# A change to a kernel

A Trainium2 kernel in raw Bass. Each change is traced through the code before it is run; then its result is given, and at the end why.

## The inputs

From the reference program:

~~~python
kernel_name = 'mk_vit_tower_cls_d1_tok_img768_r4_e5889c'
~~~

The reference program's inputs, by name, type and shape:

~~~text
x: float32 [32, 3, 128, 128]
cls_tok: float32 [1, 1, 192]
L0_tok_W_proj: float32 [192, 768]
L0_tok_b_proj: float32 [192]
L0_attn_W_Q: float32 [12, 192, 64]
L0_attn_b_Q: float32 [12, 64]
L0_attn_W_K: float32 [12, 192, 64]
L0_attn_b_K: float32 [12, 64]
L0_attn_W_V: float32 [12, 192, 64]
L0_attn_b_V: float32 [12, 64]
L0_attn_W_O: float32 [12, 64, 192]
L0_attn_b_O: float32 [192]
L0_ffn_gate_weight: float32 [8, 192]
L0_ffn_gate_bias: float32 [8]
L0_ffn_w1: float32 [8, 128, 192]
L0_ffn_w2: float32 [8, 192, 128]
L0_ffn_w3: float32 [8, 128, 192]
L0_ffn_sw1: float32 [128, 192]
L0_ffn_sw2: float32 [192, 128]
L0_ffn_sw3: float32 [128, 192]
~~~

## The kernel

This version passes the check below. Parts that the changes do not touch are left out, as marked.

~~~python
from contextlib import ExitStack
import concourse.bass as bass
from concourse import mybir
F32 = mybir.dt.float32
F32R = mybir.dt.float32r
ALU = mybir.AluOpType
ACT = mybir.ActivationFunctionType
AX_X = mybir.AxisListType.X
P = 128
HUGE = 3.0e38
IGNORE = -100000.0
LN_EPS = 1e-05
SUM_EPS = 1e-06
class Signal:
    def __init__(self, sem, per_group, before=0):
        self.sem, self.per_group, self.before = sem, per_group, before
    def at(self, g, n):
        return g * self.per_group + (self.before + n)
def vit_tower(nc, xt, w_proj, w_qkv, w_o, w_gate, w_ffn, w_2, b_heads, b_tokens, cls_rows, out):
    NG, _, KC, TG = xt.shape
    D = w_proj.shape[2]
    DR = D - P
    HP = w_o.shape[1]
    DH = 64
    HD = HP * P
    NE = w_2.shape[1]
    NR = NE - 1
    NQ = DH
    NK = NQ + 1
    IMG = TG // NQ
    NT = TG // P
    SC = 2 * NK
    NH2 = HP // 2
    VR = 64
    CB = HP
    NGRP = 4
    assert D == P + DR and DR == 64 and TG == 512 and NQ == 64
    with ExitStack() as ctx:
        def sb(name, shape, dt=F32):
            return ctx.enter_context(nc.sbuf_tensor(name, shape, dt))
        def over(base, first, name, shape, dt=F32):
            return nc.alloc_sbuf_tensor_at(name, shape, dt, offset=base + 4 * first)
        def sem(name):
            return ctx.enter_context(nc.semaphore(name))
        bank = [ctx.enter_context(nc.psum_tensor(f"bank{i}", [P, 512], F32)) for i in range(8)]
# ... lines 46 to 55 left out
        NW = w_qkv.shape[2]
        qkv_a = sb("qkv_a", [P, 2, NW], F32R)
        qkv_d = sb("qkv_d", [P, 2, NW], F32R)
        NF = w_ffn.shape[2]
        ffn_a = sb("ffn_a", [P, 2, NF], F32R)
        ffn_d = sb("ffn_d", [P, 2, NF], F32R)
        gate_a = sb("gate_a", [P, 2, NR], F32R)
        gate_d = sb("gate_d", [P, 2, NR], F32R)
# ... lines 64 to 75 left out
        xg = sb("xg", [P, KC, TG])
# ... lines 77 to 123 left out
        c_kv = pn[0:1].rearrange("p b n c -> p (b n c)")
        c_ffn = xg[0:1].rearrange("p c t -> p (c t)")[:, 0:NF]
        c_raw = c_ffn.rearrange("p (e a n) -> p e a n", a=2, n=P)
        c_hid = sb("c_hid", [P, 2, NE], F32R)
        c_cw = sb("c_cw", [1, NR])
        c_out = sb("c_out", [1, D])
        WT = NW // 3
# ... lines 131 to 144 left out
        f_hi, f_lo = sem("f_hi"), sem("f_lo")
        c_pe, c_act, c_dve, c_pool = sem("c_pe"), sem("c_act"), sem("c_dve"), sem("c_pool")
        tok_done = Signal(sem("tok_done"), NT)
        h0_done = Signal(sem("h0_done"), NT)
# ... lines 149 to 154 left out
        NQKV = 2 * HP + 2 * NT
# ... lines 156 to 179 left out
        NGS = 23
# ... lines 181 to 197 left out
        A_, D_ = slice(0, P), slice(P, D)
        RW = 384
        EARLY = 4
        def expert(c):
            return NR if c == 0 else c - 1
        def spread_after(c):
            return {EARLY: (1, 2, 3), EARLY + 1: (4, 5)}.get(c, (c,) if c > EARLY else ())
        def weighed_after(c):
            return {EARLY: (1, 2), EARLY + 1: (3, 4), EARLY + 2: (5, 6)}.get(c, (c,) if c > EARLY else ())
        def spread_bank(c):
            return bank[(0, 1, 3)[c % 3]]
        def split_products(a_hi, a_lo, d, w_a, w_d, cols):
            return [(a_hi, w_a[:, 0, cols]), (a_hi, w_a[:, 1, cols]), (a_lo, w_a[:, 0, cols]),
                    (d, w_d[:, 0, cols]), (d, w_d[:, 1, cols])]
        def qkv_third(i):
            n = (i + 1) % 3
            return slice(n * WT, (n + 1) * WT)
        def wait_apart(eng, semaphore, value):
            eng.wait_ge(semaphore, value)
            eng.sem_inc(waited, 1)
        def y_bank(t):
            return bank[(2, 3, 0, 1)[t]]
        def qkv_place(n):
            if n < 2 * HP:
                return bank[(6, 7, 4, 5)[n % 4]], n - 4 if n >= 4 else None
            banks = (0, 1, 0, 1, 0, 1, 1, 1)
            m = n - 2 * HP
            before = [i for i in range(m) if banks[i] == banks[m]]
            return bank[banks[m]], 2 * HP + before[-1] if before else None
        def projected(t):
            return bank[(0, 2, 3, 4)[t]]
        def embedded(t, first=False):
            return bank[4 + t] if first else bank[(1, 5, 6, 7)[t]]
        def class_place(n):
            return ((bank[1], None), (bank[5], None), (bank[1], 0), (bank[6], None), (bank[7], None),
                    (bank[5], 1))[n]
        block = ctx.enter_context(nc.Block())
        @block.sync
        def _(sp):
            def third(i, w, c):
                sp.dma_start(stage[:, i, :, :], w[:, :, c]).then_inc(d_raw[i], 16)
            def first(i):
                c = slice(2 * i, 2 * i + 2)
                sp.dma_start(wproj[:, c, :], w_proj[:, c, :]).then_inc(d_first[i], 16)
                sp.dma_start(xg[:, c, :], xt[0][:, c, :]).then_inc(d_first[i], 16)
            sp.dma_start(crows[:], cls_rows).then_inc(d_cls, 16)
            first(0)
            third(0, w_qkv, qkv_third(0))
            third(1, w_qkv, qkv_third(1))
            first(1)
            third(2, w_qkv, qkv_third(2))
            first(2)
            sp.dma_start(btok[:], b_tokens.to_broadcast([P, D + NR])).then_inc(d_small, 16)
            sp.dma_start(bheads[:], b_heads).then_inc(d_small, 16)
            sp.dma_start(wo_raw[:, :, 1, :], w_o).then_inc(d_wo, 16)
            for i in range(3):
                sp.wait_ge(w_hi, 2 * (i + 1))
                sp.wait_ge(w_lo, 2 * (i + 1))
                third(i, w_ffn, slice(i * WT, (i + 1) * WT))
            sp.dma_start(gate_raw[:], w_gate).then_inc(d_gate, 16)
            sp.dma_start(w2_raw[:, :, 1, :], w_2).then_inc(d_w2, 16)
            sp.wait_ge(tok_done.sem, tok_done.at(0, NT))
            sp.dma_start(xg[:], xt[1]).then_inc(x_loaded, 16)
            def store_group(g, t0=0, t1=NT):
                sp.wait_ge(y_kept.sem, y_kept.at(g, 2 * t1))
                for i in range(2):
                    dst = out[bass.ds(g * IMG + 2 * t0, 2 * (t1 - t0)), 1:1 + NQ, :].rearrange(
                        "(t i) q n -> i q t n", i=2)[i]
                    sp.dma_start(dst, h1[i * NQ:(i + 1) * NQ, t0:t1, :]).then_inc(stored, 16)
            with sp.Fori(0, NG - 2) as g:
                sp.wait_ge(tok_done.sem, tok_done.at(g + 1, NT))
                sp.dma_start(xg[:], xt[bass.ds(g + 2, 1)].rearrange("a p c t -> (a p) c t")
                             ).then_inc(x_loaded, 16)
                store_group(g)
            store_group(NG - 2)
            sp.wait_ge(c_dve, 18)
            sp.dma_start(out[:, 0, :].rearrange("(a b) n -> a b n", a=1),
                         c_out[:].unsqueeze(1).to_broadcast([1, NG * IMG, D])).then_inc(stored, 16)
            store_group(NG - 1, 0, 2)
            store_group(NG - 1, 2, 4)
            sp.wait_ge(stored, 32 + NG * 32 + 32 + 16)
        @block.gpsimd
        def _(pool):
            steps = [0]
            def step(ins):
                ins.then_inc(pool_step, 1)
                steps[0] += 1
                pool.wait_ge(pool_step, steps[0])
# ... lines 286 to 305 left out
            def rstd(var, done):
                nc.gpsimd.tensor_tensor(var, var, power[0:var.shape[0], 0:var.shape[1]], ALU.pow
                                        ).then_inc(done, 1)
# ... lines 309 to 330 left out
            def hidden_low(g, c):
                pool.wait_ge(f_up.sem, f_up.at(g, c + 1))
                e = expert(c)
                nc.gpsimd.tensor_tensor(hid_lo[:, e, :], hid[:, e, :], hid_hi[:, e, :].bitcast(F32),
                                        ALU.subtract).then_inc(f_low.sem, 1)
# ... lines 336 to 349 left out
            def rstd2_of(g):
                pool.wait_ge(ln2.sem, ln2.at(g, 7))
                rstd(mv2[:, 0:3, 1], rstd2.sem)
                pool.wait_ge(ln2.sem, ln2.at(g, 10))
                rstd(mv2[:, 3:NT, 1], rstd2.sem)
# ... lines 355 to 365 left out
            rstd2_of(NG - 1)
            pool.wait_ge(c_act, 14)
            nc.gpsimd.tensor_tensor(c_raw[:, :, 0, :], c_raw[:, :, 0, :], c_raw[:, :, 1, :], ALU.mult
                                    ).then_inc(c_pool, 1)
# ... lines 370 to 377 left out
        def _(pe):
            def embed(g, tiles):
                if tiles[0] == 0:
                    pe.wait_ge(x_loaded, g * 16)
                for t in tiles:
                    for c in range(KC):
                        mm = pe.matmul(embedded(t)[:, 0:D], xg[:, c, t * P:(t + 1) * P], wproj[:, c, :],
                                       start=(c == 0), stop=(c == KC - 1))
                    mm.then_inc(tok_done.sem, 1)
            def embed_first(i):
                pe.wait_ge(d_first[i], 32)
                for c in (2 * i, 2 * i + 1):
                    for t in range(NT):
                        mm = pe.matmul(embedded(t, first=True)[:, 0:D], xg[:, c, t * P:(t + 1) * P], wproj[:, c, :],
                                       start=(c == 0), stop=(c == KC - 1))
                        if c == KC - 1:
                            mm.then_inc(tok_done.sem, 1)
            def turn(g, normal, turned, to_a, to_d):
                for t in range(NT):
                    pe.wait_ge(normal.sem, normal.at(g, t + 1))
                    a = pe.transpose(to_a[:, t * P:(t + 1) * P], xn[:, t, 0:P], ident[:])
                    if t == NT - 1:
                        a.then_inc(turned.sem, 1)
                    d = pe.transpose(to_d[0:DR, t * P:(t + 1) * P], xn[:, t, P:D], ident[:])
                d.then_inc(turned.sem, 1)
            def wait_tokens(g, part, hi, lo):
                if part == 0:
                    pe.wait_ge(hi.sem, hi.at(g, 1))
                else:
                    pe.wait_ge(lo.sem, lo.at(g, part))
            def qkv(g, chunks):
                for n in chunks:
                    if n == 2 * HP:
                        pe.wait_ge(y_kept.sem, y_kept.at(g, 0))
                    dst, before = qkv_place(n)
                    if before is not None:
                        pe.wait_ge(qkv_kept.sem, qkv_kept.at(g, before + 1))
                    if n < 2 * HP:
                        parts = split_products(xa_hi[:], xa_lo[:], xd[:], qkv_a, qkv_d,
                                               slice(n * P, (n + 1) * P))
                        for i, (x, w) in enumerate(parts):
                            if n == 0 and i in (0, 2, 3):
                                wait_tokens(g, (0, None, 1, 2)[i], x1_hi, x1_lo)
                            mm = pe.matmul(dst[:], w, x, start=(i == 0), stop=(i == 4))
                    else:
                        t, half = divmod(n - 2 * HP, 2)
                        tok = slice(t * P, (t + 1) * P)
                        c0 = 2 * HD + half * (HD // 2)
                        parts = split_products(xa_hi[:, tok], xa_lo[:, tok], xd[:, tok], qkv_a, qkv_d,
                                               slice(c0, c0 + HD // 2))
                        for i, (x, w) in enumerate(parts):
                            mm = pe.matmul(dst[:, 0:HD // 2], x, w, start=(i == 0), stop=(i == 4))
                    mm.then_inc(qkv_done.sem, 1)
            def scores(g, t):
                dst = (bank[2], bank[3])
                if t == 0:
                    wait_apart(pe, qkv_kept.sem, qkv_kept.at(g, 2 * HP))
                    wait_apart(pe, vw_low, 2)
                for j in range(HP):
                    if t >= 1 and j % NH2 == 0:
                        wait_apart(pe, s_masked.sem, s_masked.at(g, 2 * (t - 1) + j // NH2 + 1))
                    for i in range(2):
                        c0 = ((j % NH2) * 2 + i) * NK
                        for h in range(2):
                            hs = slice(h * DH, (h + 1) * DH)
                            mm = pe.matmul(dst[j // NH2][hs, c0:c0 + NK], q[hs, j, t, i * NQ:(i + 1) * NQ],
                                           k[hs, j, 2 * t + i, :], start=True, stop=True)
                    if j % NH2 == NH2 - 1:
                        mm.then_inc(s_done.sem, 1)
            def turn_p(g, t):
                pe.wait_ge(p_done.sem, p_done.at(g, t + 1))
                for half in range(2):
                    if t >= 1:
                        pe.wait_ge(p_kept.sem, p_kept.at(g, 2 * (t - 1) + half + 1))
                    if t >= 1 and half == 0:
                        pe.wait_ge(pc_low.sem, pc_low.at(g, t))
                    for j in range(NH2):
                        jj = half * NH2 + j
                        mm = pe.transpose(bank[4 + half][:, j * P:(j + 1) * P],
                                          pn[:, t % 2, 2 * jj:2 * jj + 2, :].rearrange("p i k -> p (i k)"),
                                          ident[:])
                    if half == 0:
                        for h in range(2):
                            hs = slice(h * NQ, (h + 1) * NQ)
                            for i in range(2):
                                c0 = NH2 * P + i * NQ
                                mm = pe.matmul(bank[4][h * 32:(h + 1) * 32, c0:c0 + NQ],
                                               pcls[hs, t % 2, i, :], ident[hs, hs], start=True, stop=True)
                    mm.then_inc(p_turned.sem, 1)
            def values(g, t):
                wait_apart(pe, qkv_kept.sem, qkv_kept.at(g, 2 * HP + 2 * t + 2))
                if t >= 1:
                    wait_apart(pe, z_low.sem, z_low.at(g, 2 * t))
                for j in range(HP):
                    if j % NH2 == 0:
                        wait_apart(pe, p_kept.sem, p_kept.at(g, 2 * t + j // NH2 + 1))
                    for h in range(2):
                        for i in range(2):
                            ks = slice(i * NQ, (i + 1) * NQ)
                            mm = pe.matmul(bank[6 + i][h * DH:(h + 1) * DH, j * NQ:(j + 1) * NQ],
                                           v[ks, t, (2 * j + h) * DH:(2 * j + h + 1) * DH],
                                           pt[ks, t % 2, j, h * NQ:(h + 1) * NQ], start=True, stop=True)
                            if j == HP - 1 and h == 1:
                                mm.then_inc(z_done.sem, 1)
            def project(g, t):
                if t == 0:
                    pe.wait_ge(o_split, 4)
                pe.wait_ge(z_low.sem, z_low.at(g, 2 * t + 2))
                for j in range(HP):
                    pe.matmul(projected(t)[:, 0:2 * D], z_hi[:, j, t, :], wo[:, j].rearrange("p a n -> p (a n)"),
                              start=(j == 0), stop=False)
                    pe.matmul(projected(t)[:, 0:D], z_lo[:, j, t, :], wo[:, j, 0, :], start=False, stop=False)
                pe.wait_ge(pc_low.sem, pc_low.at(g, t + 1))
                pe.matmul(projected(t)[:, 0:2 * D], pct[:, t, :], vw[:].rearrange("p a n -> p (a n)"),
                          start=False, stop=True).then_inc(wo_done.sem, 1)
            def gate(g):
                for t in range(NT):
                    tok = slice(t * P, (t + 1) * P)
                    dst = bank[2][:, t * 2 * NR:(t + 1) * 2 * NR]
                    for i, (x, w) in enumerate(((xa_hi, gate_a), (xa_lo, gate_a), (xd, gate_d))):
                        if t == 0:
                            wait_tokens(g, i, x2_hi, x2_lo)
                        mm = pe.matmul(dst, x[:, tok], w[:].rearrange("p a e -> p (a e)"),
                                       start=(i == 0), stop=(i == 2))
                mm.then_inc(gate_done.sem, 1)
            def hidden(g, c):
                e = expert(c)
                if c == 0 and not last(g):
                    pe.wait_ge(h0_done.sem, h0_done.at(g + 1, NT))
                for n, done in ((0, f1_done), (1, f3_done)):
                    if c >= 2 and n == 0:
                        pe.wait_ge(silu_done.sem, silu_done.at(g, c - 1))
                    if c >= 2 and n == 1:
                        pe.wait_ge(f_prod.sem, f_prod.at(g, c - 1))
                    c0 = (2 * e + n) * P
                    parts = split_products(xa_hi[:], xa_lo[:], xd[:], ffn_a, ffn_d, slice(c0, c0 + P))
                    for i, (x, w) in enumerate(parts):
                        mm = pe.matmul(bank[4 + 2 * n + c % 2][:], w, x, start=(i == 0), stop=(i == 4))
                    mm.then_inc(done.sem, 1)
            def spread_weight(g, c):
                if c == 1:
                    pe.wait_ge(cw_hi.sem, cw_hi.at(g, 1))
                    pe.wait_ge(cw_lo.sem, cw_lo.at(g, 1))
                if c >= 4:
                    pe.wait_ge(f_hid.sem, f_hid.at(g, c - 3))
                pe.matmul(spread_bank(c)[:], onehot[:, expert(c), :], cwt[:], start=True, stop=True
                          ).then_inc(w_spread.sem, 1)
            def experts(g):
                for c in range(NE):
                    hidden(g, c)
                    if c == EARLY - 1:
                        pe.wait_ge(gate_step.sem, gate_base(g, NGS))
                        for t in range(NT):
                            mm = pe.matmul(bank[3][0:40, t * P:(t + 1) * P], cw[:, t, :], ident[:],
                                           start=True, stop=True)
                        mm.then_inc(cw_turned.sem, 1)
                    for n in spread_after(c):
                        spread_weight(g, n)
                    if c == 6 and last(g):
                        class_hidden()
                    if c == 7 and last(g):
                        class_output()
            def down(g):
                for t in range(NT):
                    for n in range(NE):
                        e = expert(n)
                        if t == 0:
                            pe.wait_ge(f_up.sem, f_up.at(g, n + 1))
                            if n < NE - 1:
                                pe.wait_ge(f_low.sem, f_low.at(g, n + 1))
                            else:
                                pe.wait_ge(f_last.sem, f_last.at(g, 1))
                        tok = slice(t * P, (t + 1) * P)
                        pe.matmul(y_bank(t)[:, 0:2 * D], hid_hi[:, e, tok],
                                  w2[:, e].rearrange("p a n -> p (a n)"), start=(n == 0), stop=False)
                        mm = pe.matmul(y_bank(t)[:, 0:D], hid_lo[:, e, tok], w2[:, e, 0, :],
                                       start=False, stop=(n == NE - 1))
                    mm.then_inc(y_done.sem, 1)
            def last(g):
                return isinstance(g, int) and g == NG - 1
            def gate_base(g, n):
                return gate_step.at(g, n) + (NGS if last(g) else 0)
            def class_columns(n):
                pe.matmul(bank[n][:, 0:2], c_xn[:, 0:P], ones[0:1, :], start=True, stop=True)
                pe.matmul(bank[n][:, 2:4], c_xn[:, P:2 * P], ones[0:1, :], start=True, stop=True
                          ).then_inc(c_pe, 1)
            def class_row(dst, w_a, w_d, c0):
                parts = split_products(c_a_hi[:, 0:1], c_a_lo[:, 0:1], c_d[:, 0:1], w_a, w_d,
                                       slice(c0, c0 + RW))
                for i, (x, w) in enumerate(parts):
                    mm = pe.matmul(dst[0:1, 0:RW], x, w, start=(i == 0), stop=(i == 4))
                return mm
            def turn_rows(dst, row, count):
                for n in range(count):
                    mm = pe.matmul(dst[:, 2 * n:2 * n + 2], row(n), ones[0:1, :], start=True, stop=True)
                mm.then_inc(c_pe, 1)
            def class_gate():
                for i, (x, w) in enumerate(((c_a_hi, gate_a), (c_a_lo, gate_a), (c_d, gate_d))):
                    mm = pe.matmul(bank[0][0:1, 256:256 + 2 * NR], x[:, 0:1],
                                   w[:].rearrange("p a e -> p (a e)"), start=(i == 0), stop=(i == 2))
                mm.then_inc(c_pe, 1)
            def class_ffn(n):
                dst, before = class_place(n)
                if before is not None:
                    pe.wait_ge(c_act, 8 + before)
                class_row(dst, ffn_a, ffn_d, n * RW).then_inc(c_pe, 1)
            def class_hidden():
                pe.wait_ge(c_pool, 4)
                turn_rows(bank[2], lambda e: c_raw[:, e, 0, :], NE)
            def class_output():
                pe.wait_ge(c_dve, 16)
                for e in range(NE):
                    pe.matmul(bank[2][0:1, 0:2 * D], c_hid[:, 0, e:e + 1],
                              w2[:, e].rearrange("p a n -> p (a n)"), start=(e == 0), stop=False)
                    mm = pe.matmul(bank[2][0:1, 0:D], c_hid[:, 1, e:e + 1], w2[:, e, 0, :],
                                   start=False, stop=(e == NE - 1))
                mm.then_inc(c_pe, 1)
            pe.wait_ge(consts, 1)
            pe.wait_ge(c_dve, 4)
            class_columns(0)
            pe.wait_ge(c_act, 2)
            pe.wait_ge(c_dve, 5)
            embed_first(0)
            for n in range(2):
                for i in range(2):
                    pe.wait_ge(w_hi, 2 * n + 2)
                    pe.wait_ge(w_lo, 2 * n + 2)
                    mm = class_row(bank[2 * n + i], qkv_a, qkv_d, HD + (2 * n + i) * RW)
                if n == 1:
                    mm.then_inc(c_pe, 1)
                embed_first(n + 1)
            pe.wait_ge(c_act, 3)
            turn_rows(bank[0], lambda n: c_kv[:, n * P:(n + 1) * P], 2 * HP)
            turn(0, xn1, x1_turned, bank[2], bank[4])
            pe.wait_ge(d_wo, 16)
            pe.wait_ge(c_dve, 7)
            for j in range(HP):
                pe.matmul(bank[3][0:VR, 0:D], vblk[:, j, :], wo_raw[:, j, 1, :], start=(j == 0), stop=False)
            pe.matmul(bank[3][0:VR, 0:D], const_row[:], bo, start=False, stop=True).then_inc(c_pe, 1)
            pe.wait_ge(consts, 2)
            pe.wait_ge(w_hi, 6)
            pe.wait_ge(w_lo, 6)
            def attention(g):
                if last(g):
                    pe.wait_ge(x1_lo.sem, x1_lo.at(g, 2))
                    for n in range(2):
                        mm = pe.matmul(bank[5][0:1, 0:D], ones[0:VR, 0:1], vw[0:VR, n, :].bitcast(F32),
                                       start=(n == 0), stop=(n == 1))
                    mm.then_inc(c_pe, 1)
                    qkv(g, range(3))
                    pe.wait_ge(y_kept.sem, y_kept.at(g, 0))
                    pe.wait_ge(c_dve, 12)
                    class_columns(1)
                    qkv(g, range(3, 6))
                    pe.wait_ge(c_act, 6)
                    pe.wait_ge(c_dve, 13)
                    class_gate()
                    qkv(g, range(6, 2 * HP))
                    pe.wait_ge(gate_step.sem, gate_step.at(g, 1))
                else:
                    qkv(g, range(2 * HP))
                v0 = 2 * HP
                qkv(g, range(v0, v0 + 1))
                scores(g, 0)
                qkv(g, range(v0 + 1, v0 + 2))
                scores(g, 1)
                qkv(g, range(v0 + 2, v0 + 4))
                scores(g, 2)
                qkv(g, range(v0 + 4, v0 + 5))
                turn_p(g, 0)
                qkv(g, range(v0 + 5, v0 + 6))
                values(g, 0)
                turn_p(g, 1)
                qkv(g, range(v0 + 6, v0 + 7))
                scores(g, 3)
                project(g, 0)
                values(g, 1)
                qkv(g, range(v0 + 7, v0 + 8))
                turn_p(g, 2)
                project(g, 1)
                values(g, 2)
                turn_p(g, 3)
                pe.wait_ge(qkv_kept.sem, qkv_kept.at(g, NQKV))
                embed_or_class(g, 0)
                project(g, 2)
                values(g, 3)
                embed_or_class(g, 1)
                project(g, 3)
            def embed_or_class(g, n):
                if last(g):
                    class_ffn(n)
                    if n == 1:
                        class_ffn(2)
                else:
                    embed(g + 1, [n])
            with pe.Fori(0, NG - 1) as g:
                attention(g)
                embed(g + 1, [2])
                turn(g, xn2, x2_turned, bank[0], bank[3])
                embed(g + 1, [3])
                pe.wait_ge(f_lo, 8)
                gate(g)
                experts(g)
                pe.wait_ge(silu_done.sem, silu_done.at(g, NE))
                turn(g + 1, xn1, x1_turned, bank[4], bank[5])
                down(g)
            g = NG - 1
            attention(g)
            for n in range(3, NF // RW):
                class_ffn(n)
            turn(g, xn2, x2_turned, bank[0], bank[3])
            gate(g)
            experts(g)
            pe.wait_ge(c_dve, 18)
            down(g)
        @block.scalar
        def _(act):
            def split_hi(g, turned, hi, from_a, from_d):
                act.wait_ge(turned.sem, turned.at(g, 1))
                nc.scalar.copy(xa_hi[:], from_a[:]).then_inc(hi.sem, 1)
                act.wait_ge(turned.sem, turned.at(g, 2))
                nc.scalar.copy(xd[0:DR, :], from_d[0:DR, :]).then_inc(hi.sem, 1)
            def keep_qkv(g, chunks):
                for n in chunks:
                    act.wait_ge(qkv_done.sem, qkv_done.at(g, n + 1))
                    src = qkv_place(n)[0]
                    if n < HP:
                        ins = nc.scalar.activation(q[:, n].rearrange("p t c -> p (t c)"), src[:], ACT.Identity,
                                                   bias=bq[:, n:n + 1])
                    elif n < 2 * HP:
                        ins = nc.scalar.activation(k[:, n - HP, :, 0:NQ],
                                                   src[:].rearrange("p (m c) -> p m c", c=NQ), ACT.Identity,
                                                   bias=bk[:, n - HP:n - HP + 1])
                    else:
                        if n == 2 * HP:
                            act.wait_ge(f_lo, 8)
                        t, half = divmod(n - 2 * HP, 2)
                        ins = nc.scalar.copy(v[:, t, half * (HD // 2):(half + 1) * (HD // 2)],
                                             src[:, 0:HD // 2])
                    ins.then_inc(qkv_kept.sem, 1)
            def exp(g, t):
                act.wait_ge(s_shifted.sem, s_shifted.at(g, t + 1))
                nc.scalar.activation(s[:, t % 2, :], s[:, t % 2, :], ACT.Exp).then_inc(s_exp.sem, 1)
            def keep_p(g, t):
                for half in range(2):
                    act.wait_ge(p_turned.sem, p_turned.at(g, 2 * t + half + 1))
                    if half == 0:
                        nc.scalar.copy(pct[0:VR, t, :], bank[4][0:VR, NH2 * P:(NH2 + 1) * P])
                    nc.scalar.copy(pt[:, t % 2, half * NH2:(half + 1) * NH2, :].rearrange("p j c -> p (j c)"),
                                   bank[4 + half][:, 0:NH2 * P]).then_inc(p_kept.sem, 1)
            def keep_z(g, t):
                for i in range(2):
                    act.wait_ge(z_done.sem, z_done.at(g, 2 * t + i + 1))
                    nc.scalar.copy(z_hi[:, :, t, i * NQ:(i + 1) * NQ],
                                   bank[6 + i][:, 0:HP * NQ].rearrange("p (j c) -> p j c", c=NQ)
                                   ).then_inc(z_kept.sem, 1)
            def attention(g):
                v0 = 2 * HP
                if last(g):
                    keep_qkv(g, range(3))
                    class_hi(1, 6)
                    keep_qkv(g, range(3, 9))
                    act.wait_ge(gate_step.sem, gate_step.at(g, 2))
                    nc.scalar.activation(g_sc[0:1, 0, :], g_sc[0:1, 0, :], ACT.Exp, scale=-1.0
                                         ).then_inc(c_act, 1)
                    keep_qkv(g, range(9, v0 + 2))
                else:
                    keep_qkv(g, range(v0 + 2))
                exp(g, 0)
                keep_qkv(g, range(v0 + 2, v0 + 4))
                exp(g, 1)
                keep_qkv(g, range(v0 + 4, v0 + 5))
                keep_p(g, 0)
                keep_qkv(g, range(v0 + 5, v0 + 6))
                exp(g, 2)
                keep_z(g, 0)
                keep_p(g, 1)
                keep_qkv(g, range(v0 + 6, v0 + 7))
                exp(g, 3)
                keep_z(g, 1)
                keep_qkv(g, range(v0 + 7, v0 + 8))
                keep_p(g, 2)
                keep_z(g, 2)
                keep_p(g, 3)
                if last(g):
                    keep_class_row(0)
                keep_z(g, 3)
            def keep_class_row(n):
                act.wait_ge(c_pe, 8 + n)
                nc.scalar.copy(c_ffn[:, n * RW:(n + 1) * RW], class_place(n)[0][0:1, 0:RW]).then_inc(c_act, 1)
            def experts(g):
                act.wait_ge(gate_step.sem, gate_base(g, 2))
                nc.scalar.activation(g_sc[:], g_sc[:], ACT.Exp, scale=-1.0).then_inc(g_exp.sem, 1)
                if last(g):
                    nc.scalar.activation(c_raw[:, :, 0, :], c_raw[:, :, 0, :], ACT.Silu).then_inc(c_act, 1)
                for c in range(NE):
                    act.wait_ge(f1_done.sem, f1_done.at(g, c + 1))
                    if c >= 2:
                        act.wait_ge(f_prod.sem, f_prod.at(g, c - 1))
                    nc.scalar.activation(silu[:, c % 2, :], bank[4 + c % 2][:], ACT.Silu
                                         ).then_inc(silu_done.sem, 1)
                    for n in (0,) if c == 2 else weighed_after(c - 1):
                        hidden_up(g, n)
                    if c == EARLY - 1:
                        act.wait_ge(cw_turned.sem, cw_turned.at(g, 1))
                        nc.scalar.copy(cwt[:], bank[3][0:40, :]).then_inc(cw_hi.sem, 1)
                for n in weighed_after(NE - 1):
                    hidden_up(g, n)
            def hidden_up(g, c):
                if c == 0:
                    act.wait_ge(f_prod.sem, f_prod.at(g, 1))
                else:
                    act.wait_ge(f_hid.sem, f_hid.at(g, c))
                nc.scalar.copy(hid_hi[:, expert(c), :], hid[:, expert(c), :]
                               ).then_inc(f_up.sem, 1)
            def last(g):
                return isinstance(g, int) and g == NG - 1
            def gate_base(g, n):
                return gate_step.at(g, n) + (NGS if last(g) else 0)
            def class_hi(b, c_pe_step):
                act.wait_ge(c_pe, c_pe_step)
                nc.scalar.copy(c_a_hi[:], bank[b][:, 0:2]).then_inc(c_act, 1)
                nc.scalar.copy(c_d[:], bank[b][:, 2:4]).then_inc(c_act, 1)
            def expert_weights_hi(i):
                act.wait_ge(d_raw[i], 32)
                c = slice(i * WT, (i + 1) * WT)
                for n, w in enumerate((ffn_a, ffn_d)):
                    nc.scalar.copy(w[:, 0, c], stage[:, i, n, :]).then_inc(f_hi, 1)
            class_hi(0, 1)
            for i in range(3):
                act.wait_ge(d_raw[i], 16)
                for n, w in enumerate((qkv_a, qkv_d)):
                    nc.scalar.copy(w[:, 0, qkv_third(i)], stage[:, i, n, :]).then_inc(w_hi, 1)
            act.wait_ge(c_pe, 2)
            for n in range(4):
                ins = nc.scalar.copy(c_kv[:, n * RW:(n + 1) * RW], bank[n][0:1, 0:RW])
            ins.then_inc(c_act, 1)
            expert_weights_hi(0)
            expert_weights_hi(1)
            split_hi(0, x1_turned, x1_hi, bank[2], bank[4])
            act.wait_ge(c_pe, 4)
            nc.scalar.copy(vw[0:VR, 0, :], bank[3][0:VR, 0:D])
            nc.scalar.copy(vw[VR:P, 0, :], bank[3][0:VR, 0:D]).then_inc(c_act, 1)
            expert_weights_hi(2)
            act.wait_ge(d_small, 32)
            with act.Fori(0, NG - 1) as g:
                attention(g)
                split_hi(g, x2_turned, x2_hi, bank[0], bank[3])
                experts(g)
                split_hi(g + 1, x1_turned, x1_hi, bank[4], bank[5])
            g = NG - 1
            attention(g)
            for n in range(1, NF // RW):
                keep_class_row(n)
            split_hi(g, x2_turned, x2_hi, bank[0], bank[3])
            experts(g)
        @block.vector
        def _(dve):
            def split_lo(g, hi, lo, from_a, from_d):
                dve.wait_ge(hi.sem, hi.at(g, 1))
                nc.vector.tensor_tensor(xa_lo[:], from_a[:], xa_hi[:].bitcast(F32), ALU.subtract
                                        ).then_inc(lo.sem, 1)
                dve.wait_ge(hi.sem, hi.at(g, 2))
                nc.vector.tensor_tensor(xd[DR:P, :], from_d[0:DR, :], xd[0:DR, :].bitcast(F32),
                                        ALU.subtract).then_inc(lo.sem, 1)
            def keep_h0(g, tiles, first=False):
                for t in tiles:
                    dve.wait_ge(tok_done.sem, tok_done.at(g, t + 1))
                    nc.vector.tensor_tensor(h0[:, t, :], embedded(t, first)[:, 0:D], bproj, ALU.add
                                            ).then_inc(h0_done.sem, 1)
            def h0_stats(g, tiles):
                for t in tiles:
                    dve.wait_ge(h0_done.sem, h0_done.at(g, t + 1))
                    nc.vector.bn_stats(stats1[:, t, :], h0[:, t, :]).then_inc(ln1.sem, 1)
            def keep_h1(g, t):
                dve.wait_ge(wo_done.sem, wo_done.at(g, t + 1))
                if t == 0:
                    dve.wait_ge(y_stored.sem, y_stored.at(g, 0))
                nc.vector.tensor_tensor(h1[:, t, :], projected(t)[:, 0:D], h0[:, t, :], ALU.add
                                        ).then_inc(h1_done.sem, 1)
                dve.wait_ge(h1_done.sem, h1_done.at(g, 2 * t + 1))
                nc.vector.tensor_tensor(h1[:, t, :], projected(t)[:, D:2 * D], h1[:, t, :], ALU.add
                                        ).then_inc(h1_done.sem, 1)
                dve.wait_ge(h1_done.sem, h1_done.at(g, 2 * t + 2))
                nc.vector.bn_stats(stats2[:, t, :], h1[:, t, :]).then_inc(ln2.sem, 1)
            def low_z(g, t):
                for i in range(2):
                    dve.wait_ge(z_kept.sem, z_kept.at(g, 2 * t + i + 1))
                    img = slice(i * NQ, (i + 1) * NQ)
                    nc.vector.tensor_tensor(z_lo[:, :, t, img],
                                            bank[6 + i][:, 0:HP * NQ].rearrange("p (j c) -> p j c", c=NQ),
                                            z_hi[:, :, t, img].bitcast(F32), ALU.subtract
                                            ).then_inc(z_low.sem, 1)
            def low_pc(g, t):
                dve.wait_ge(p_kept.sem, p_kept.at(g, 2 * t + 1))
                nc.vector.tensor_tensor(pct[VR:P, t, :], bank[4][0:VR, NH2 * P:(NH2 + 1) * P],
                                        pct[0:VR, t, :].bitcast(F32), ALU.subtract).then_inc(pc_low.sem, 1)
            def aggregate(g, tiles, stats, mv, ln, before=0):
                n = before + len(tiles)
                wait_apart(dve, ln.sem, ln.at(g, n))
                for t in tiles:
                    nc.vector.bn_aggr(mv[:, t, :], stats[:, t, :]).then_inc(ln.sem, 1)
                dve.wait_ge(ln.sem, ln.at(g, n + len(tiles)))
                var = mv[:, tiles[0]:tiles[-1] + 1, 1]
                nc.vector.tensor_scalar(var, var, LN_EPS, None, ALU.add).then_inc(ln.sem, 1)
            def normalise(g, tiles, h, mv, rstd, normal, after=1):
                dve.wait_ge(rstd.sem, rstd.at(g, after))
                for t in tiles:
                    m, r = mv[:, t, 0:1], mv[:, t, 1:2]
                    nc.vector.tensor_scalar(xn[:, t, :], h[:, t, :], m, r, ALU.subtract, ALU.mult
                                            ).then_inc(normal.sem, 1)
            def class_norm(row, n):
                nc.vector.bn_stats(c_stats[:], row).then_inc(c_dve, 1)
                dve.wait_ge(c_dve, n + 1)
                nc.vector.bn_aggr(c_mv[:], c_stats[:]).then_inc(c_dve, 1)
                dve.wait_ge(c_dve, n + 2)
                nc.vector.tensor_scalar(c_mv[:, 1:2], c_mv[:, 1:2], LN_EPS, None, ALU.add).then_inc(c_dve, 1)
                dve.wait_ge(c_pool, 1 if n == 0 else 2)
                m, r = c_mv[:, 0:1], c_mv[:, 1:2]
                nc.vector.tensor_scalar(c_xn[:, 0:P], row[:, 0:P], m, r, ALU.subtract, ALU.mult)
                nc.vector.tensor_scalar(c_xn[:, P:2 * P].rearrange("p (a b) -> p a b", a=2),
                                        row[:, P:D].unsqueeze(1).to_broadcast([1, 2, DR]), m, r,
                                        ALU.subtract, ALU.mult).then_inc(c_dve, 1)
            def mask(g, t):
                b = t % 2
                src = (bank[2], bank[3])
                if t >= 2:
                    dve.wait_ge(p_done.sem, p_done.at(g, t - 1))
                half_c = NH2 * SC
                for half in range(2):
                    dve.wait_ge(s_done.sem, s_done.at(g, 2 * t + half + 1))
                    nc.vector.scalar_tensor_tensor(
                        out=s[:, b, half * half_c:(half + 1) * half_c].rearrange("p (n c) -> p n c", c=NK),
                        in0=src[half][:, 0:half_c].rearrange("p (n c) -> p n c", c=NK),
                        scalar=float(DH) ** -0.5,
                        in1=causal[:].unsqueeze(1).to_broadcast([P, 2 * NH2, NK]),
                        op0=ALU.mult, op1=ALU.min).then_inc(s_masked.sem, 1)
            def shift(g, t):
                b = t % 2
                sv = s[:, b, :].rearrange("p (n c) -> p n c", c=NK)
                dve.wait_ge(s_masked.sem, s_masked.at(g, 2 * t + 2))
                nc.vector.tensor_reduce(smax[:, b, :], sv, AX_X, ALU.max).then_inc(s_max.sem, 1)
                dve.wait_ge(s_max.sem, s_max.at(g, t + 1))
                nc.vector.tensor_tensor(sv, sv, smax[:, b, :].unsqueeze(2).to_broadcast([P, 2 * HP, NK]),
                                        ALU.subtract).then_inc(s_shifted.sem, 1)
            def sums(g, t):
                b = t % 2
                dve.wait_ge(s_exp.sem, s_exp.at(g, t + 1))
                nc.vector.tensor_reduce(rsum[:, b, :], s[:, b, :].rearrange("p (n c) -> p n c", c=NK),
                                        AX_X, ALU.add).then_inc(s_sum.sem, 1)
                dve.wait_ge(s_sum.sem, s_sum.at(g, 2 * t + 1))
                nc.vector.reciprocal(rsum[:, b, :], rsum[:, b, :]).then_inc(s_sum.sem, 1)
            def route(np, nt, logits, exp_done, at, between={}):
                sc, ss, gs = g_sc[0:np, 0:nt], g_s[0:np, 0:nt], g_gs[0:np, 0:nt]
                lg, rank, tot = g_lg[0:np, 0:nt], g_rank[0:np, 0:nt], g_sum[0:np, 0:nt]
                done = [0]
                def step(ins):
                    ins.then_inc(gate_step.sem, 1)
                    done[0] += 1
                    if done[0] in between:
                        between[done[0]]()
                    dve.wait_ge(gate_step.sem, at(done[0]))
                def ranks(val, n, dst):
                    cmp, eq = g_cmp[0:np, 0:nt, 0:n, 0:n], g_eq[0:np, 0:nt, 0:n, 0:n]
                    vi = val.unsqueeze(2).to_broadcast([np, nt, n, n])
                    vj = val.unsqueeze(3).to_broadcast([np, nt, n, n])
                    nc.vector.tensor_tensor(cmp, vi, vj, ALU.is_gt)
                    step(nc.vector.tensor_tensor(eq, vi, vj, ALU.is_equal))
                    step(nc.vector.tensor_tensor(
                        eq, eq, earlier[0:np, 0:n, 0:n].unsqueeze(1).to_broadcast([np, nt, n, n]), ALU.mult))
                    step(nc.vector.tensor_tensor(cmp, cmp, eq, ALU.add))
                    step(nc.vector.tensor_reduce(dst, cmp, AX_X, ALU.add))
                step(nc.vector.tensor_copy(lg, logits))
                step(nc.vector.tensor_tensor(sc, lg[:, :, 0:NR], lg[:, :, NR:2 * NR], ALU.add))
                exp_done()
                step(nc.vector.tensor_scalar(sc, sc, 1.0, None, ALU.add))
# ... lines 954 to 973 left out
            def weights(np, nt, ss, tot):
                for c in (0, 32):
                    ins = nc.vector.tensor_tensor(cw[0:np, 0:nt, c:c + NR], ss,
                                                  tot.unsqueeze(2).to_broadcast([np, nt, NR]), ALU.mult)
                return ins
            def last(g):
                return isinstance(g, int) and g == NG - 1
            def gate_base(g, n):
                return gate_step.at(g, n) + (NGS if last(g) else 0)
            def gating(g):
                dve.wait_ge(gate_done.sem, gate_done.at(g, 1))
                between = {2: lambda: None if last(g) else h0_stats(g + 1, [0, 1]), 11: lambda: product(g, 0), 15: lambda: product(g, 1)}
                n, ss, tot = route(
                    P, NT, bank[2][:, 0:2 * NR * NT].rearrange("p (t c) -> p t c", t=NT),
                    lambda: dve.wait_ge(g_exp.sem, g_exp.at(g, 1)), lambda n: gate_base(g, n), between)
                assert n + 1 == NGS, n
                dve.wait_ge(gate_step.sem, gate_base(g, n))
                weights(P, NT, ss, tot).then_inc(gate_step.sem, 1)
            def keep_weights(g):
                dve.wait_ge(cw_turned.sem, cw_turned.at(g, 1))
                dve.wait_ge(cw_hi.sem, cw_hi.at(g, 1))
                nc.vector.tensor_tensor(cwt[32:40, :], bank[3][32:40, :], cwt[32:40, :].bitcast(F32),
                                        ALU.subtract).then_inc(cw_lo.sem, 1)
            def product(g, c):
                dve.wait_ge(silu_done.sem, silu_done.at(g, c + 1))
                dve.wait_ge(f3_done.sem, f3_done.at(g, c + 1))
                nc.vector.tensor_tensor(hid[:, expert(c), :], bank[6 + c % 2][:], silu[:, c % 2, :], ALU.mult
                                        ).then_inc(f_prod.sem, 1)
            def weigh(g, c):
                dve.wait_ge(f_prod.sem, f_prod.at(g, c + 1))
                dve.wait_ge(w_spread.sem, w_spread.at(g, c))
                h = hid[:, expert(c), :]
                nc.vector.tensor_tensor(h, spread_bank(c)[:], h, ALU.mult).then_inc(f_hid.sem, 1)
            def experts(g):
                for c in range(2, NE):
                    if c == 8 and last(g):
                        dve.wait_ge(c_pe, 15)
                        nc.vector.tensor_tensor(c_out[:], bank[2][0:1, 0:D], c_h1[:], ALU.add
                                                ).then_inc(c_dve, 1)
                        dve.wait_ge(c_dve, 17)
                        nc.vector.tensor_tensor(c_out[:], bank[2][0:1, D:2 * D], c_out[:], ALU.add
                                                ).then_inc(c_dve, 1)
                    product(g, c)
                    if c == EARLY - 1:
                        keep_weights(g)
                    if c == 2 and not last(g):
                        h0_stats(g + 1, [2, 3])
                    for n in weighed_after(c):
                        weigh(g, n)
                    if c == 6 and last(g):
                        dve.wait_ge(c_pe, 14)
                        cols = bank[2][:, 0:2 * NE].rearrange("p (e n) -> p e n", n=2)[:, :, 0]
                        nc.vector.tensor_copy(c_hid[:, 0, :], cols).then_inc(c_dve, 1)
                        dve.wait_ge(c_dve, 15)
                        nc.vector.tensor_tensor(c_hid[:, 1, :], cols, c_hid[:, 0, :].bitcast(F32),
                                                ALU.subtract).then_inc(c_dve, 1)
                    if not last(g):
                        if c == 3:
                            aggregate(g + 1, range(NT), stats1, mv1, ln1)
                        if c in (4, 5):
                            normalise(g + 1, [c - 4], h0, mv1, rstd1, xn1)
                        if c == 7:
                            normalise(g + 1, [2, 3], h0, mv1, rstd1, xn1)
            def last_low(g):
                e = expert(NE - 1)
                dve.wait_ge(f_up.sem, f_up.at(g, NE))
                nc.vector.tensor_tensor(hid_lo[:, e, :], hid[:, e, :], hid_hi[:, e, :].bitcast(F32),
                                        ALU.subtract).then_inc(f_last.sem, 1)
            def keep_y(g):
                for t in range(NT):
                    dve.wait_ge(y_done.sem, y_done.at(g, t + 1))
                    for n in range(2):
                        nc.vector.tensor_tensor(h1[:, t, :], y_bank(t)[:, n * D:(n + 1) * D], h1[:, t, :],
                                                ALU.add).then_inc(y_kept.sem, 1)
                        if n == 0:
                            dve.wait_ge(y_kept.sem, y_kept.at(g, 2 * t + 1))
# ... lines 1050 to 1053 left out
            def class_lo(b, act_step):
                dve.wait_ge(c_act, act_step)
                nc.vector.tensor_tensor(c_a_lo[:], bank[b][:, 0:2], c_a_hi[:].bitcast(F32), ALU.subtract)
                nc.vector.tensor_tensor(c_d[DR:P, :], bank[b][DR:P, 2:4], c_d[DR:P, :].bitcast(F32),
                                        ALU.subtract).then_inc(c_dve, 1)
            def weights_lo(i):
                c = qkv_third(i)
                for n, w in enumerate((qkv_a, qkv_d)):
                    dve.wait_ge(w_hi, 2 * i + n + 1)
                    nc.vector.tensor_tensor(w[:, 1, c], stage[:, i, n, :], w[:, 0, c].bitcast(F32),
                                            ALU.subtract).then_inc(w_lo, 1)
# ... lines 1065 to 1085 left out
            split_lo(0, x1_hi, x1_lo, bank[2], bank[4])
            dve.wait_ge(c_act, 4)
            for h in range(2):
                nc.vector.tensor_tensor(vw[h * VR:(h + 1) * VR, 1, :], bank[3][0:VR, 0:D],
# ... lines 1090 to 1100 left out
            def attention(g):
                mask(g, 0)
                shift(g, 0)
                mask(g, 1)
                sums(g, 0)
                shift(g, 1)
                mask(g, 2)
                sums(g, 1)
                shift(g, 2)
                low_pc(g, 0)
                low_z(g, 0)
                sums(g, 2)
                low_pc(g, 1)
                mask(g, 3)
                shift(g, 3)
                sums(g, 3)
                low_z(g, 1)
                low_pc(g, 2)
                keep_h1(g, 0)
                low_z(g, 2)
                low_pc(g, 3)
                keep_h1(g, 1)
                keep_h1(g, 2)
                aggregate(g, range(3), stats2, mv2, ln2)
                low_z(g, 3)
                normalise(g, range(3), h1, mv2, rstd2, xn2)
                keep_h1(g, 3)
                aggregate(g, range(3, NT), stats2, mv2, ln2, before=7)
                normalise(g, range(3, NT), h1, mv2, rstd2, xn2, after=2)
# ... lines 1130 to 1146 left out
            n, ss, tot = route(1, 1, bank[0][0:1, 256:256 + 2 * NR].rearrange("p (t c) -> p t c", t=1),
                               lambda: dve.wait_ge(c_act, 7), lambda n: gate_step.at(g, n))
            dve.wait_ge(gate_step.sem, gate_step.at(g, n))
            weights(1, 1, ss, tot).then_inc(gate_step.sem, 1)
# ... lines 1151 to 1158 left out
def kernel(x, cls_tok, L0_tok_W_proj, L0_tok_b_proj, L0_attn_W_Q, L0_attn_b_Q, L0_attn_W_K, L0_attn_b_K,
# ... lines 1160 to 1165 left out
    B, C, H, W = x.shape
    p, groups = 16, 4
    D = L0_tok_W_proj.shape[0]
# ... lines 1169 to 1172 left out
    def chunks(w):
        return np.asarray(w).reshape(-1, 128, w.shape[-1]).transpose(1, 0, 2)
    def blocks(w):
        return np.stack([w[0:128], np.concatenate([w[128:], w[128:]])], 1)
    def heads_last(w):
        return np.asarray(w).transpose(1, 0, 2).reshape(D, nh * dh)
    def by_pair(b):
        return np.asarray(b).reshape(nh // 2, 2 * dh).T
# ... lines 1181 to 1198 left out
    args = [nc.dram_tensor(name, a.shape, F32, kind="ExternalInput").ap() for name, a in arrays.items()]
    out = nc.dram_tensor("out", (B, n + 1, D), F32, kind="ExternalOutput").ap()
# ... lines 1201 to 1204 left out
~~~

## The check

Each version is built for the chip and then run in the instruction-level simulator with its race detector on. The run must end, and the outputs must be finite and agree with the reference within bounds. A version can fail by a data race, a semaphore race, a deadlock, NaN or inf, wrong values, a read of memory that it has not written, or a refusal by the build. The simulator fills memory that was never written with NaN and refuses most reads of bytes that still belong to an earlier tile.

## Change 1, to the kernel above

~~~diff
--- before.py
+++ after.py
@@ -504,6 +504,8 @@
                 e = expert(c)
                 if c == 0 and not last(g):
                     pe.wait_ge(h0_done.sem, h0_done.at(g + 1, NT))
+                if c == 1 and last(g):
+                    pe.wait_ge(c_act, 13)
                 for n, done in ((0, f1_done), (1, f3_done)):
                     if c >= 2 and n == 0:
                         pe.wait_ge(silu_done.sem, silu_done.at(g, c - 1))
@@ -683,9 +685,11 @@
                 down(g)
             g = NG - 1
             attention(g)
-            for n in range(3, NF // RW):
+            for n in range(3, 4):
                 class_ffn(n)
             turn(g, xn2, x2_turned, bank[0], bank[3])
+            for n in range(4, NF // RW):
+                class_ffn(n)
             gate(g)
             experts(g)
             pe.wait_ge(c_dve, 18)
@@ -736,11 +740,11 @@
                 if last(g):
                     keep_qkv(g, range(3))
                     class_hi(1, 6)
-                    keep_qkv(g, range(3, 9))
+                    keep_qkv(g, range(3, 7))
                     act.wait_ge(gate_step.sem, gate_step.at(g, 2))
                     nc.scalar.activation(g_sc[0:1, 0, :], g_sc[0:1, 0, :], ACT.Exp, scale=-1.0
                                          ).then_inc(c_act, 1)
-                    keep_qkv(g, range(9, v0 + 2))
+                    keep_qkv(g, range(7, v0 + 2))
                 else:
                     keep_qkv(g, range(v0 + 2))
                 exp(g, 0)
@@ -827,9 +831,11 @@
                 split_hi(g + 1, x1_turned, x1_hi, bank[4], bank[5])
             g = NG - 1
             attention(g)
-            for n in range(1, NF // RW):
+            for n in range(1, 4):
                 keep_class_row(n)
             split_hi(g, x2_turned, x2_hi, bank[0], bank[3])
+            for n in range(4, NF // RW):
+                keep_class_row(n)
             experts(g)
         @block.vector
         def _(dve):
~~~

### Trace

1. Hunks in order.
 - `hidden`: PE waits `c_act` 13 at `c == 1` in the last group (banks 5 and 7).
 - PE tail: `class_ffn(3)` stays before `turn(g, xn2, ...)`; `class_ffn(4)` and `(5)` move after it (banks 7, 5; turn uses 0, 3).
 - ACT `attention`: the class Exp (`c_act` 7) moves from after chunk 8 to after chunk 6.
 - ACT tail: `keep_class_row(4)` and `(5)` move after `split_hi`; they write `c_ffn`, which aliases `c_raw`, in `xg[0:1]`.

2. Sizes. `c_kv` is written as 4 × 384 = 1536 = 2·HD, so HD = 768, HP = 6, NW = 2304. `stage` takes thirds of both `w_qkv` and `w_ffn`, so NF = 2304, NF // RW = 6 and NE = 9. This agrees with `c_act`: `class_hi` 2, `c_kv` 3, `vw` 4, `class_hi(1, 6)` 6, Exp 7, rows 0 to 5 give 8 to 13, Silu 14. The pool wait `c_act, 14` fits. `c_pe`: `class_gate` 7, rows 8 to 13, `class_hidden` 14, matching `c_pe, 8 + n`.

3. Does the earlier Exp stall? ACT now waits for `gate_step.at(g, 2)` after `keep_qkv(g, range(3, 7))`. Keeping chunk 6 needs `qkv_done` 7; PE issues chunk 6 after `class_gate()`, and chunk 6 itself needs only `qkv_kept` 3. PE then does chunks 7 to 10 (chunk 10 needs kept 7, which ACT has given) and stalls at chunk 11, needing kept 8. DVE's route reads bank 0 after the class gate; its steps 1 and 2 use only that data, and `exp_done` is `c_act` 7, supplied by this Exp. The lines before `route` are partly left out, but the count of 7 is unchanged. No cycle shows.

4. Does the tail deadlock? PE: `class_ffn(3)`, `turn`, `class_ffn(4)`, `class_ffn(5)` with `pe.wait_ge(c_act, 8 + 1)`, then `gate`. ACT: rows 1, 2, 3 raise `c_act` to 11 before `split_hi`, so the wait for 9 is met. `split_hi` needs `x2_turned`, which precedes `class_ffn(4)`. Rows 4 and 5 need `c_pe` 12 and 13, given before `gate`. `hidden(1)` waits 13 from row 5, which needs nothing later on PE. No cycle.

5. Banks. `class_ffn(4)` writes bank 7: its last readers are `keep_z(3)` and `low_z(3)`, covered by `project(g, 3)` waiting `z_low.at(g, 8)`. `class_ffn(5)` reuses bank 5 after row 1 has been read, `c_act` 9. Row 4 is read from 7 and row 5 from 5. Beside them PE writes bank 2 (`gate`) and banks 4 and 6 (`hidden(0)`). Bank 6 held row 3: its copy precedes `split_hi` on ACT, a strict FIFO by the Trainium skill's PSUM page, and `gate` waits for `x2_hi`. `hidden(1)` writes 5 and 7 after `c_act` 13. Banks 1 and 3 for spreading come later still. The PSUM side closes at `pe.wait_ge(c_act, 13)`.

6. Now the SBUF side of the moved rows. Who reads `c_ffn` first? ACT's own `nc.scalar.activation(c_raw[:, :, 0, :], c_raw[:, :, 0, :], ACT.Silu)` in `experts`. Rows 4 and 5 write columns 1536 to 2303, which in `(e a n)` with 256 columns per expert are experts 6, 7 and 8, both halves. Silu reads and overwrites the `a = 0` half of those. So it is read-after-write and write-after-write on one engine. Which wait lies between?

7. Between row 5 and Silu stand `act.wait_ge(gate_step.sem, gate_base(g, 2))` and the Exp on `g_sc`, which touches other bytes. Follow the gate wait backwards: `gate_step` at base 2 comes from DVE's route step 2; that follows `dve.wait_ge(gate_done.sem, ...)`; that follows PE's `gate`, which waits on `x2_hi` and `x2_lo`. The `x2_hi` increments are on the two `split_hi` copies.

8. Before the change, all rows preceded `split_hi` on ACT. The `x2_hi` increments therefore followed them, and the gate chain came back to ACT carrying their completion. Now rows 4 and 5 are after those increments. Does anything else in the chain observe `c_act` 12 or 13? PE before `gate`: only `c_act` 9. DVE's `gating` before step 2: `gate_done`, and at step 2 in the last group the `between` entry yields `None`. The only wait for 13 is in `hidden(1)`, which PE reaches after `gate_done` has been raised. So `gate_step` can reach base 2 with rows 4 and 5 not known to be complete.

9. Does ACT's own queue order suffice? The queue is FIFO in issue, which is not a statement that the write has landed before the next read. The Trainium skill's Vector engine page records a stale read between consecutive instructions on one engine, with a ScalarE accumulator output read as the next `scale` among its cases, and says AWS's compiler treats a same-engine read-after-write as needing a semaphore. It also says one intervening DVE op hid the effect in measurement; here Exp intervenes, on ACT. That may keep the values right but it is not an ordering that a race detector can see.

10. Does this kernel elsewhere depend on bare ACT order for such a pair? ACT's `silu[:, c % 2, :]` rewrite waits `f_prod`, and `hidden_up` reads DVE's data behind `f_hid` or `f_prod`. `keep_p` writes `pct` and `pt`, which other engines read. On DVE and pool the own-semaphore wait is written out (`keep_h1`, `step`). No printed ACT instruction reads another ACT instruction's result without a chain through another engine, except the pair in step 6.

11. Remaining reads. Pool multiplies `c_raw` after `c_act` 14, which includes rows and Silu. `class_hidden` waits `c_pool` 4. Those are closed.

12. Weighing. Deadlock, bank and count checks close. The one open pair is rows 4 and 5 written to `c_ffn` and read by Silu on ACT with no wait covering them, since the former cover through `x2_hi` is lost. The likely values are right, but the detector should report the unordered same-engine access. The remaining doubt is whether the detector takes ACT's FIFO as an order. The forecast is a data race.

Verdict before the run: it fails with a data race (chance of passing: 30 in 100).

### Result

The version failed with a data race.

~~~text
RaceCondition: Single-core race (core 0)
READ(xg) without proper synchronization with prior op WRITE(xg) which is Activation instruction #280, but this READ is only synchronized with Activation instructions through #279.
Prior Instruction I-2472 : ACT TensorCopy wait:S[c_pe]>=12 out=[dt.float32@xg_set+1536:[[3072, 1], [1, 384]]] in=[dt.float32@bank7_set:[[512, 1], [1, 384]]]  update:S[c_act]++1
Current Instruction I-2477 : ACT Activation out=[dt.float32@xg_set:[[3072, 1], [256, 9], [1, 128]]] in=[dt.float32@xg_set:[[3072, 1], [256, 9], [1, 128]], 0, 1, 0] func=ActivationFunctionType.Silu  update:S[c_act]++1
~~~

## Trying a fix

Step 8 found it: I-2472 is row 4 (`c_pe` 12, offset 1536, bank 7), I-2477 is the `c_raw` Silu, and cover ends at instruction 279, short of 280. Row 5, unreported, is equally uncovered. Waiting for `c_act` 13 immediately before Silu covers both and keeps the later copies.

~~~diff
--- before.py
+++ after.py
@@ -774,4 +774,5 @@
                 nc.scalar.activation(g_sc[:], g_sc[:], ACT.Exp, scale=-1.0).then_inc(g_exp.sem, 1)
                 if last(g):
+                    act.wait_ge(c_act, 13)
                     nc.scalar.activation(c_raw[:, :, 0, :], c_raw[:, :, 0, :], ACT.Silu).then_inc(c_act, 1)
                 for c in range(NE):
~~~

Rows 0 to 5 raise `c_act` from 8 to 13, so the new wait covers both late copies and is met by instructions already ahead of it on ACT. Silu still gives 14, now ordered after that wait, and the count for pool is unchanged. PE needs nothing from Silu to produce rows 4 and 5, so no cycle forms. What remains is a second fault behind the first, in bank reuse or the left-out lines; that seems unlikely. Chance of passing: 90 in 100.

The patched version passed the check.

The run confirms the diagnosis in the simulator; the patched version was not run on a chip. The patch cures the fault: `act.wait_ge(c_act, 13)` holds the Silu until all six rows have completed, and only in the last group. The later copies and the earlier Exp are kept. The wait in `hidden` stays necessary, since it holds PE back from banks 5 and 7. No run tested the change's other hunks alone.

## Why change 1 failed

A read on ACT of bytes that ACT itself wrote needs an explicit drain between, or a wait for an increment made by that write or by something ordered after it; the check does not take issue order for it. Before the change all rows preceded `split_hi`, so the chain through `x2_hi`, `gate` and `gate_step` returned to ACT vouching for them.

The Trainium skill's Vector engine page measures stale same-engine reads, one involving ScalarE. This pair has an Exp in between, and harm on a chip was not tested.

The trace in hindsight. The forecast before the change was run was right, and by the real cause. Steps 6 to 8 decided it, and they hold.

Step 3 rested partly on left-out lines before `route`. Step 9's remark that the intervening Exp "may keep the values right" was a guess that no run shows. The result settles step 12's doubt: the detector does not take ACT's FIFO as an order between an ACT write and a later ACT read of the same bytes. The patched version, which keeps the moved rows and the earlier Exp, supports the closings of steps 3 to 5 in simulation.

To carry over. When writes move past the instruction whose semaphore increment begins a chain that vouches for them, check that each later access that relied on the chain, on their own engine too, still waits on a count raised by those writes or after them.
